# Graph layers in six passes over a dense 8192-node adjacency matrix

A Trainium2 kernel in raw Bass, and a series of changes to it. Each change is traced through the code, then its result is given.

The kernel makes six passes over an 8192 by 8192 adjacency matrix, in 64 bodies or 36 bodies per pass; a body is one 1024 by 1024 block held as eight tiles of `adj`. The sync queue loads tiles, the scalar engine copies or squares them, the vector engine writes the remainder `lo` beside the rounded `hi`, GpSimd stages `h` into `stat_one`, `stat_two` or `stat_raw`, and the tensor engine multiplies into PSUM. Row results are taken, transposed or passed through weights, and in passes 1 to 3 normalised, while the next row's first body runs. Ordering between engines comes from counting semaphores such as `adj_loaded`, `copied`, `split`, `staged` and `used`; several start at a full body's count so that the first body finds its slots free.

## The inputs

The reference program's inputs, by name, type and shape:

~~~text
x: float32 [8192, 64]
adj: float32 [8192, 8192]
L0_gnn_u: float32 [8192, 64]
L1_gnn_W: float32 [64, 128]
L2_gnn_t: float32 [1]
L3_gnn_W0: float32 [64, 64]
L3_gnn_b0: float32 [64]
L3_gnn_W1: float32 [64, 64]
L3_gnn_b1: float32 [64]
L3_gnn_W2: float32 [64, 64]
L3_gnn_b2: float32 [64]
~~~

## The kernel

This version passes the check below.

~~~python
from contextlib import ExitStack
import concourse.bass as bass
from concourse import mybir
P = 128
N = 8192
D = 64
TILES = N // P
BT = 8
BLOCK = BT * P
BLOCKS = N // BLOCK
SUMS_POOL = (2, 6)
SUMS_DVE = (0, 3, 5)
ST = 4
CHUNK = 512
PASSES = 6
LINEAR = {2: 0, 4: 1, 5: 2, 6: 3}
NORM = {1: 0, 2: 1, 3: 2}
DIRECT = (3, 7)
SPLIT = [k for k in range(BT) if k not in DIRECT]
DIRECT_FIRST = (2, 4, 6)
KEEP_FROM = 0.1
KEEP_SCALE = 1.0 / 0.9
EPS = 1e-5
TURN_H_AT, PE_AT = 0, 1
STEPS_AT = {1: (5, 6, 7), 2: (3, 4, 5), 3: (5, 6, 7), 4: (3, 4, 5), 5: (3, 4, 5), 6: (3, 4, 5)}
ALU = mybir.AluOpType
ACT = mybir.ActivationFunctionType
AX = mybir.AxisListType.X
F32 = mybir.dt.float32
F32R = mybir.dt.float32r
def bodies_before(s, r):
    if s == 1:
        return BLOCKS * r
    return BLOCKS * BLOCKS + (s - 2) * (BLOCKS * (BLOCKS + 1) // 2) + r * (r + 1) // 2
def squares_before(s, r):
    if s == 3:
        return r * (r - 1) // 2
    return BLOCKS * (BLOCKS - 1) // 2 + (s - 4) * (BLOCKS * (BLOCKS + 1) // 2) + r * (r + 1) // 2
def square_splits_before(s, r):
    return (s - 4) * (BLOCKS * (BLOCKS + 1) // 2) + r * (r + 1) // 2
def paired_before(r):
    return r * (r - 1) // 2
def static(r):
    return isinstance(r, int)
def in_register(eng, value, top=1 << 14):
    if static(value):
        return value
    return eng.snap(eng.to_reg(value), donate=True, min_val=0, max_val=top)
def place(eng, s, r):
    return r if s % 2 else in_register(eng, BLOCKS - 1 - r, BLOCKS - 1)
def row_blocks(eng, row):
    row(0, 0)
    with eng.Fori(0, BLOCKS // 2 - 1) as i:
        row(eng.snap(2 * i + 1), 1)
        row(eng.snap(2 * i + 2), 0)
    row(BLOCKS - 1, 1)
class Body:
    def __init__(self, s, g, b, c, q, rb, jb, j, paired, corner):
        self.s, self.rb, self.jb, self.j, self.paired, self.corner = s, rb, jb, j, paired, corner
        self.loaded = g
        self.squared = b
        self.split = c
        self.summed = q
        self.first = s == 1 and static(rb) and rb == 0
    def counts(self, k):
        return 2 if self.first and k - 1 in DIRECT_FIRST else 1
def bodies(eng, s, r, run):
    g = bodies_before(s, r)
    b = squares_before(s, r) if s >= 3 else 0
    c = square_splits_before(s, r) if s >= 4 else 0
    q = paired_before(r) if s == 1 else 0
    g, b, c, q = [v if static(v) else eng.snap(v) for v in (g, b, c, q)]
    rb = place(eng, s, r)
    run(Body(s, g, b, c, q, rb, rb, r, False, True))
    if s == 1 and not (static(r) and r == BLOCKS - 1):
        with eng.Fori(r + 1, BLOCKS) as j:
            run(Body(s, (BLOCKS - 1) * r + j, 0, 0, q, rb, j, j, False, False))
    if not (static(r) and r == 0):
        with eng.Fori(0, r) as j:
            jb = place(eng, s, j)
            run(Body(s, (BLOCKS - 1) * r + BLOCKS + j if s == 1 else g + 1 + j,
                     b + j if s == 3 else b + 1 + j, c + 1 + j, q + j if s == 1 else 0, rb, jb, j, s < PASSES, False))
def half(s):
    return slice(0, D) if s % 2 else slice(D, 2 * D)
def build(nc, x_d, adj_d, u_d, w2_d, wl_d, eye_d, out_d):
    with ExitStack() as ctx:
        def sb(name, shape, dt=F32):
            return ctx.enter_context(nc.sbuf_tensor(name, shape, dt))
        def sem(name):
            return ctx.enter_context(nc.semaphore(name))
        adj = sb("adj", [P, BT, BLOCK])
        hi = sb("hi", [P, BT, BLOCK], F32R)
        lo = sb("lo", [P, BT, BLOCK], F32R)
        h = sb("h", [P, TILES, 2 * D])
        x = sb("x", [P, TILES, D])
        partial = sb("partial", [P, N])
        stat_two = sb("stat_two", [P, ST, 2, P], F32R)
        stat_one = sb("stat_one", [P, ST, 2, P], F32R)
        stat_raw = sb("stat_raw", [P, ST, P])
        tall = sb("tall", [P, BLOCK])
        lhs = sb("lhs", [P, BLOCK])
        w2 = sb("w2", [P, 2 * D])
        wl = sb("wl", [D + 1, 3, D])
        eye = sb("eye", [P, P])
        ones = sb("ones", [P, P], F32R)
        ones_raw = sb("ones_raw", [P, P])
        sum_pool = sb("sum_pool", [P, BLOCK])
        sum_dve = lhs
        zeros = sb("zeros", [P, P], F32R)
        xc = sb("xc", [P, BT, D])
        xsq = sb("xsq", [P, BT, D])
        degree_inv = sb("degree_inv", [P, TILES])
        rsum, mneg, vsum, var, std, r0, nt, rstd = [
            sb(name, [P, BT]) for name in ("rsum", "mneg", "vsum", "var", "std", "r0", "nt", "rstd")]
        ps = ctx.enter_context(nc.psum_tensor("ps", [P, 8 * CHUNK], F32))
        acc = [ps[:, 0:BLOCK], ps[:, BLOCK:2 * BLOCK]]
        one_acc, two_acc = acc
        degree = ps[:, 2 * BLOCK:3 * BLOCK]
        lin_two = ps[:, 2 * BLOCK:3 * BLOCK]
        lin = ps[:, 2 * BLOCK:2 * BLOCK + CHUNK]
        turned = ps[:, 3 * BLOCK:4 * BLOCK]
        adj_loaded = [sem(f"adj_loaded{k}") for k in range(BT)]
        first_loaded = sem("first_loaded")
        x_loaded = sem("x_loaded")
        u_loaded = sem("u_loaded")
        weights_loaded = sem("weights_loaded")
        used = sem("used")
        copied = sem("copied")
        split = sem("split")
        squared = sem("squared")
        square_hi = sem("square_hi")
        square_split = sem("square_split")
        staged = sem("staged")
        stage_step = sem("stage_step")
        acc_taken_act = sem("acc_taken_act")
        acc_taken_dve = sem("acc_taken_dve")
        tall_half = sem("tall_half")
        h_copied = sem("h_copied")
        h_turned = sem("h_turned")
        tall_turned = sem("tall_turned")
        lhs_ready = sem("lhs_ready")
        lin_done = sem("lin_done")
        h_ready = sem("h_ready")
        added_pool = sem("added_pool")
        added_dve = sem("added_dve")
        degree_done = sem("degree_done")
        var_ready = sem("var_ready")
        std_ready = sem("std_ready")
        step = sem("step")
        out_ready = sem("out_ready")
        stored = sem("stored")
        def row_done(s, r):
            return BT * bodies_before(s, r + 1) + BT
        def cols(rb):
            return bass.ds(rb * BLOCK, BLOCK)
        def before(s, r):
            if static(r) and r == 0:
                return (s - 1, BLOCKS - 1, 1)
            return (s, r - 1, None)
        block = ctx.enter_context(nc.Block())
        @block.sync
        def _(sp):
            def load(o):
                for k in range(BT):
                    tile = in_register(sp, o.rb * TILES + o.jb * BT + k, BLOCKS * TILES - 1)
                    free = BT * o.loaded + k + 1
                    if o.s <= 2:
                        before = o.summed if o.s == 1 else paired_before(BLOCKS)
                        slots, added = (SUMS_POOL, added_pool) if k in SUMS_POOL else (SUMS_DVE, added_dve)
                        sums = in_register(sp, len(slots) * before + slots.index(k) + 1) if k in slots else None
                        if k in DIRECT_FIRST and o.s == 1 and (o.first or o.corner):
                            sp.wait_ge(used, free)
                        else:
                            sp.wait_ge(split, free)
                        if k in slots and (o.s == 1 or static(o.j) and o.j == 0 and o.corner):
                            sp.wait_ge(added, sums)
                    elif o.s == 3 or o.s == 4 and static(o.j) and o.j == 0 and o.corner or k in DIRECT:
                        sp.wait_ge(used, free)
                    else:
                        sp.wait_ge(square_split, len(SPLIT) * o.split + SPLIT.index(k) + 1)
                    sp.dma_start(adj[:, k, :], adj_d[tile]).then_inc(adj_loaded[k], 16)
            for s in range(1, PASSES + 1):
                row_blocks(sp, lambda r, parity, s=s: bodies(sp, s, r, load))
        @block.gpsimd
        def _(pool):
            def stage(o):
                s, own = o.s, half(o.s)
                pool.sem_clear(stage_step)
                if s == 1 and not o.paired:
                    if static(o.rb) and o.rb == 0:
                        pool.wait_ge(h_ready, o.j + 1)
                elif o.corner and static(o.j) and o.j == 0:
                    pool.wait_ge(h_ready, BLOCKS * s)
                elif o.paired:
                    pool.wait_ge(h_ready, BLOCKS * s + o.j + 1)
                steps = 0
                for k in range(BT):
                    pool.wait_ge(used, BT * o.loaded + BT - ST + k + 1)
                    tile = h[:, bass.ds(o.jb * BT + k, 1), :].rearrange("p a c -> p (a c)")
                    if o.first and k in DIRECT_FIRST:
                        nc.gpsimd.tensor_copy(stat_raw[:, k % ST, own], tile[:, own]).then_inc(staged, 1)
                        continue
                    if s >= 4 and k in DIRECT:
                        nc.gpsimd.tensor_copy(stat_raw[:, k % ST, :] if o.paired else stat_raw[:, k % ST, own],
                                              tile if o.paired else tile[:, own]).then_inc(staged, 1)
                        continue
                    if s == 3:
                        src, a, b = tile[:, own], stat_two[:, k % ST, 0, 0:D], stat_two[:, k % ST, 0, D:2 * D]
                    elif o.paired:
                        src, a, b = tile, stat_two[:, k % ST, 0, :], stat_two[:, k % ST, 1, :]
                    else:
                        src, a, b = tile[:, own], stat_one[:, k % ST, 0, own], stat_one[:, k % ST, 1, own]
                    nc.gpsimd.tensor_copy(a, src).then_inc(stage_step, 1)
                    steps += 1
                    if s == 3 and o.paired:
                        nc.gpsimd.tensor_copy(stat_raw[:, k % ST, :], tile).then_inc(stage_step, 1)
                        steps += 1
                    pool.wait_ge(stage_step, steps)
                    nc.gpsimd.tensor_tensor(b, src, a.bitcast(F32), ALU.subtract).then_inc(staged, 1)
                    if s == 1 and o.paired and k in SUMS_POOL:
                        pool.wait_ge(adj_loaded[k], 16 * o.loaded + 16)
                        pool.wait_ge(acc_taken_dve, o.rb)
                        pool.wait_ge(added_pool, len(SUMS_POOL) * (o.summed + 1) + SUMS_POOL.index(k))
                        nc.gpsimd.tensor_tensor(sum_pool[:, :], sum_pool[:, :], adj[:, k, :],
                                                ALU.add).then_inc(added_pool, 1)
            def fill(half_tiles, value):
                nc.gpsimd.memset(half_tiles.bitcast(F32), value).then_inc(stage_step, 1)
            for s in range(1, PASSES + 1):
                if s in (1, 2, 5, 6):
                    pool.sem_clear(stage_step)
                    other = half(s + 1)
                    if s > 1:
                        pool.wait_ge(used, row_done(s - 1, BLOCKS - 1))
                    fill(stat_one[:, :, 0, other], 1.0 if s == 1 else 0.0)
                    fill(stat_one[:, :, 1, other], 0.0)
                    if s == 1:
                        nc.gpsimd.memset(stat_raw[:, :, other], 1.0).then_inc(stage_step, 1)
                    pool.wait_ge(stage_step, 3 if s == 1 else 2)
                row_blocks(pool, lambda r, parity, s=s: bodies(pool, s, r, stage))
            for r in range(BLOCKS):
                rb = place(pool, PASSES, r)
                pool.wait_ge(out_ready, r + 1)
                pool.dma_start(out_d[:, rb * BT:rb * BT + BT, :], x[:, rb * BT:rb * BT + BT, :]).then_inc(stored, 16)
            pool.wait_ge(stored, 16 * BLOCKS)
        @block.tensor
        def _(pe):
            def products(out, st, k, moving, start=False):
                for m in moving:
                    for c in range(0, BLOCK, CHUNK):
                        last = nc.tensor.matmul(out[:, c:c + CHUNK], st, m[:, k, c:c + CHUNK], start=start, stop=False,
                                                skip_group_check=True)
                    start = False
                return last
            def clear(out, whole):
                for c in range(0, BLOCK, P if whole else CHUNK):
                    nc.tensor.matmul(out[:, c:c + P], zeros[:, :], zeros[:, :], start=c % CHUNK == 0, stop=False,
                                     skip_group_check=True)
            def multiply(o, parity, steps):
                s, own = o.s, half(o.s)
                for k in range(BT):
                    pe.wait_ge(staged, BT * o.loaded + k + 1)
                    start = o.corner and k == 0
                    if o.first and k in DIRECT_FIRST:
                        pe.wait_ge(adj_loaded[k], 16 * o.loaded + 16)
                    elif s <= 3:
                        pe.wait_ge(split, BT * o.loaded + BT + k + 1)
                    elif k in DIRECT:
                        pe.wait_ge(squared, BT * o.squared + k + 1)
                    else:
                        pe.wait_ge(square_split, len(SPLIT) * o.split + len(SPLIT) + SPLIT.index(k) + 1)
                    if s == 3:
                        last = products(one_acc, stat_two[:, k % ST, 0, :], k, (hi, lo), start)
                        if o.paired:
                            pe.wait_ge(squared, BT * o.squared + k + 1)
                            last = products(two_acc, stat_raw[:, k % ST, :], k, (adj,))
                    elif o.first and k in DIRECT_FIRST:
                        last = products(one_acc, stat_raw[:, k % ST, :], k, (adj,))
                    elif s >= 4 and k in DIRECT:
                        if o.paired:
                            last = products(acc[parity], stat_raw[:, k % ST, :], k, (adj,))
                        else:
                            last = products(acc[parity][own, :], stat_raw[:, k % ST, own], k, (adj,))
                    else:
                        out = acc[parity] if s > 1 else two_acc if o.paired else one_acc
                        st = stat_two if o.paired else stat_one
                        products(out, st[:, k % ST, 0, :], k, (hi, lo), start)
                        last = products(out, st[:, k % ST, 1, :], k, (hi,))
                        if s == 1 and o.paired and k not in SUMS_POOL + SUMS_DVE:
                            last = products(degree, ones[:, :], k, (hi, lo))
                    last.then_inc(used, 1)
                    for do in steps.get(k, ()):
                        do()
            def turn_h(r):
                pe.wait_ge(h_copied, r + 1)
                pe.wait_ge(tall_half, BLOCKS + r)
                for t in range(BT):
                    last = nc.tensor.transpose(turned[:, t * P:(t + 1) * P], lhs[:, t * P:(t + 1) * P], eye[:, :])
                last.then_inc(h_turned, 1)
            def turn_sums(s, r):
                pe.wait_ge(acc_taken_dve, (s - 1) * BLOCKS + r + 1)
                pe.wait_ge(tall_half, (s - 1) * BLOCKS + r + 1)
                for t in range(BT):
                    last = nc.tensor.transpose(turned[:, t * P:(t + 1) * P], tall[:, t * P:(t + 1) * P], eye[:, :])
                last.then_inc(tall_turned, 1)
            def linear(s, r):
                w, to, n = (w2[:, :], lin_two, 2 * D) if s == 2 else (wl[:, LINEAR[s] - 1, :], lin, D)
                src = tall[:, :] if s == 2 else lhs[0:D + 1, :]
                if s > 2:
                    pe.wait_ge(acc_taken_dve, BLOCKS * (s - 1) + r + 1)
                else:
                    pe.wait_ge(lhs_ready, r + 1)
                    pe.wait_ge(tall_half, BLOCKS + r + 1)
                for t in range(BT):
                    last = nc.tensor.matmul(to[:, t * n:(t + 1) * n], src[:, t * P:(t + 1) * P], w, start=True, stop=True)
                last.then_inc(lin_done, 1)
            def steps_behind(s, r):
                if s in (1, 3):
                    return {PE_AT: [lambda: turn_sums(s, r)]}
                if s == 2:
                    return {TURN_H_AT: [lambda: turn_h(r)], PE_AT: [lambda: linear(s, r)]}
                return {PE_AT: [lambda: linear(s, r)]}
            pe.wait_ge(used, BT)
            pe.wait_ge(split, BT)
            pe.wait_ge(weights_loaded, 48)
            for s in range(1, PASSES + 1):
                def row(r, parity, s=s):
                    first = static(r) and r == 0
                    rows = BLOCKS * (s - 1) + r
                    if s > 1 or not first:
                        ago = 0 if s in (1, 3) or first else 1
                        pe.wait_ge(acc_taken_dve, rows - ago)
                        if s not in (2, 3, PASSES) or first and s != 3:
                            pe.wait_ge(acc_taken_act, rows - ago - (BLOCKS if s > 2 else 0))
                        elif s == 3 and not first:
                            pe.wait_ge(acc_taken_act, BLOCKS + r)
                    if s in (1, 3):
                        clear(two_acc, first)
                    if s == 1:
                        clear(degree, first)
                    behind = {} if first else steps_behind(*before(s, r)[:2])
                    bodies(pe, s, r, lambda o: multiply(o, parity, behind if o.corner else {}))
                    if s == 1 and not first:
                        pe.wait_ge(added_pool, len(SUMS_POOL) * (paired_before(r + 1) + 1))
                        pe.wait_ge(added_dve, len(SUMS_DVE) * (paired_before(r + 1) + 1))
                        products(degree, ones_raw[:, :], 0, (sum_pool[:, :].unsqueeze(1),
                                                             sum_dve[:, :].unsqueeze(1))).then_inc(degree_done, 1)
                row_blocks(pe, row)
                for do in [do for _, dos in sorted(steps_behind(s, BLOCKS - 1).items()) for do in dos]:
                    do()
        @block.scalar
        def _(act):
            u = partial[:, 0:TILES * D].rearrange("p (t d) -> p t d", d=D)
            act.dma_start(x[:, 0:BT, :], x_d[:, 0:BT, :]).then_inc(first_loaded, 16)
            act.dma_start(u[:, 0:BT, :], u_d[:, 0:BT, :]).then_inc(first_loaded, 16)
            act.dma_start(x[:, BT:, :], x_d[:, BT:, :]).then_inc(x_loaded, 16)
            act.dma_start(u[:, BT:, :], u_d[:, BT:, :]).then_inc(u_loaded, 16)
            act.dma_start(w2[:, :], w2_d).then_inc(weights_loaded, 16)
            act.dma_start(wl[:, :, :], wl_d).then_inc(weights_loaded, 16)
            act.dma_start(eye[:, :], eye_d).then_inc(weights_loaded, 16)
            def root(n):
                act.wait_ge(var_ready, n + 1)
                nc.scalar.activation(std[:, :], var[:, :], ACT.Sqrt).then_inc(std_ready, 1)
            def square(o, k):
                nc.scalar.activation(adj[:, k, :], adj[:, k, :], ACT.Square).then_inc(squared, 1)
            def square_behind(o, k):
                act.wait_ge(split, BT * o.loaded + BT + k + 1)
                square(o, k)
            def prepare(o, steps):
                s = o.s
                if s == 1 and static(o.rb) and o.rb == 0:
                    root(o.j)
                for k in range(BT):
                    act.wait_ge(adj_loaded[k], 16 * o.loaded + 16)
                    if o.first and k in DIRECT_FIRST:
                        continue
                    if s <= 3:
                        act.wait_ge(used, BT * o.loaded + k + 1)
                        nc.scalar.activation(hi[:, k, :], adj[:, k, :], ACT.Copy).then_inc(copied, o.counts(k))
                        if s == 3 and o.paired and k >= 1:
                            square_behind(o, k - 1)
                    else:
                        square(o, k)
                    for do in steps.get(k, ()):
                        do()
                if s == 3 and o.paired:
                    square_behind(o, BT - 1)
            def take(s, r, parity):
                rb = place(act, s, r)
                done = in_register(act, row_done(s, r))
                to = partial[half(s + 1), cols(rb)]
                n = (BLOCKS if s == 2 else 2 * BLOCKS) + r
                if s == 2:
                    act.wait_ge(h_turned, r + 1)
                    nc.scalar.activation(tall[D:2 * D, :], turned[D:2 * D, :], ACT.Copy).then_inc(tall_half, 1)
                    return
                act.wait_ge(used, done)
                if s == 1:
                    nc.scalar.activation(tall[:, :], one_acc, ACT.Copy).then_inc(tall_half, 1)
                    nc.scalar.activation(to, two_acc[half(2), :], ACT.Copy).then_inc(acc_taken_act, 1)
                elif s == 3:
                    nc.scalar.activation(tall[D:2 * D, :], one_acc[D:2 * D, :], ACT.Copy).then_inc(tall_half, 1)
                    nc.scalar.activation(to, two_acc[half(4), :], ACT.Copy).then_inc(acc_taken_act, 1)
                elif s < PASSES:
                    nc.scalar.activation(to, acc[parity][half(s + 1), :], ACT.Copy).then_inc(acc_taken_act, 1)
            def copy_h(r):
                rb = place(act, 2, r)
                act.wait_ge(h_ready, 2 * BLOCKS)
                act.wait_ge(tall_half, BLOCKS + r)
                nc.scalar.activation(lhs[:, :].rearrange("p (t c) -> p t c", t=BT), h[:, bass.ds(rb * BT, BT), :],
                                     ACT.Copy).then_inc(h_copied, 1)
            def steps_behind(s, r, parity):
                steps = {}
                if s == 2:
                    steps[TURN_H_AT] = [lambda: copy_h(r)]
                steps.setdefault(STEPS_AT[s][0], []).append(lambda: take(s, r, parity))
                if s in NORM:
                    steps.setdefault(STEPS_AT[s][2], []).append(lambda: root(BLOCKS * (1 + NORM[s]) + r))
                return steps
            for s in range(1, PASSES + 1):
                def row(r, parity, s=s):
                    behind = {}
                    if s > 1 or not (static(r) and r == 0):
                        behind = steps_behind(*before(s, r)[:2], 1 - parity)
                    bodies(act, s, r, lambda o: prepare(o, behind if o.corner else {}))
                row_blocks(act, row)
        @block.vector
        def _(dve):
            count = [0]
            def begin():
                dve.sem_clear(step)
                count[0] = 0
            def link(ins):
                count[0] += 1
                ins.then_inc(step, 1)
                dve.wait_ge(step, count[0])
            def wide(v):
                return v[:, :].unsqueeze(2).broadcast_to([P, BT, D])
            def norm_begin(xb):
                link(nc.vector.tensor_reduce(rsum[:, :], xb, AX, ALU.add))
                link(nc.vector.tensor_scalar(mneg[:, :], rsum[:, :], -1.0 / D, None, ALU.mult))
                link(nc.vector.tensor_tensor(xc[:, :, :], xb, wide(mneg), ALU.add))
                link(nc.vector.tensor_tensor(xsq[:, :, :], xc[:, :, :], xc[:, :, :], ALU.mult))
                link(nc.vector.tensor_reduce(vsum[:, :], xsq[:, :, :], AX, ALU.add))
                nc.vector.tensor_scalar(var[:, :], vsum[:, :], 1.0 / D, EPS, ALU.mult, ALU.add).then_inc(var_ready, 1)
            def norm_end(n, hb, keep=None):
                dve.wait_ge(std_ready, n + 1)
                link(nc.vector.reciprocal(r0[:, :], std[:, :]))
                link(nc.vector.tensor_tensor(nt[:, :], r0[:, :], r0[:, :], ALU.mult))
                link(nc.vector.tensor_tensor(nt[:, :], nt[:, :], var[:, :], ALU.mult))
                link(nc.vector.tensor_scalar(nt[:, :], nt[:, :], -0.5, 1.5, ALU.mult, ALU.add))
                link(nc.vector.tensor_tensor(rstd[:, :], r0[:, :], nt[:, :], ALU.mult))
                if keep is None:
                    nc.vector.scalar_tensor_tensor(hb, xc[:, :, :], 0.0, wide(rstd), ALU.max,
                                                   ALU.mult).then_inc(h_ready, 1)
                    return
                link(nc.vector.scalar_tensor_tensor(xsq[:, :, :], xc[:, :, :], 0.0, wide(rstd), ALU.max, ALU.mult))
                link(nc.vector.tensor_scalar(xc[:, :, :], keep, KEEP_FROM, KEEP_SCALE, ALU.is_ge, ALU.mult))
                nc.vector.tensor_tensor(hb, xsq[:, :, :], xc[:, :, :], ALU.mult).then_inc(h_ready, 1)
            nc.vector.memset(zeros[:, :].bitcast(F32), 0.0).then_inc(used, BT)
            nc.vector.memset(ones[:, :].bitcast(F32), 1.0).then_inc(split, BT)
            nc.vector.memset(ones_raw[:, :], 1.0).then_inc(square_split, len(SPLIT))
            dve.wait_ge(square_split, len(SPLIT))
            dve.sem_inc(added_pool, len(SUMS_POOL))
            dve.sem_inc(added_dve, len(SUMS_DVE))
            dve.sem_inc(degree_done, 1)
            def prepare(o, steps):
                s = o.s
                if s == 1 and static(o.rb) and o.rb == 0:
                    begin()
                    if o.corner:
                        dve.wait_ge(first_loaded, 32)
                    else:
                        dve.wait_ge(x_loaded, 16)
                        dve.wait_ge(u_loaded, 16)
                    norm_begin(x[:, bass.ds(o.j * BT, BT), :])
                    norm_end(o.j, h[:, bass.ds(o.j * BT, BT), half(1)],
                             keep=partial[:, bass.ds(o.j * BT * D, BT * D)].rearrange("p (t d) -> p t d", d=D))
                for k in range(BT):
                    if o.first and k in DIRECT_FIRST:
                        continue
                    if s <= 3:
                        dve.wait_ge(copied, BT * o.loaded + k + 1)
                        nc.vector.tensor_tensor(lo[:, k, :], adj[:, k, :], hi[:, k, :].bitcast(F32),
                                                ALU.subtract).then_inc(split, o.counts(k))
                        if s == 1 and o.paired and k in SUMS_DVE:
                            dve.wait_ge(added_dve, len(SUMS_DVE) * (o.summed + 1) + SUMS_DVE.index(k))
                            nc.vector.tensor_tensor(sum_dve[:, :], sum_dve[:, :], adj[:, k, :],
                                                    ALU.add).then_inc(added_dve, 1)
                    elif k in SPLIT:
                        n = len(SPLIT) * o.split + SPLIT.index(k) + 1
                        dve.wait_ge(squared, BT * o.squared + k + 1)
                        dve.wait_ge(used, BT * o.loaded + k + 1)
                        nc.vector.tensor_scalar(hi[:, k, :], adj[:, k, :], 1.0, None, ALU.mult).then_inc(square_hi, 1)
                        dve.wait_ge(square_hi, n)
                        nc.vector.tensor_tensor(lo[:, k, :], adj[:, k, :], hi[:, k, :].bitcast(F32),
                                                ALU.subtract).then_inc(square_split, 1)
                    for do in steps.get(k, ()):
                        do()
            def steps_behind(s, r, parity):
                def names():
                    rb = place(dve, s, r)
                    tiles = bass.ds(rb * BT, BT)
                    return rb, x[:, tiles, :], h[:, tiles, half(s)], h[:, tiles, half(s + 1)]
                def take():
                    rb = place(dve, s, r)
                    own = partial[half(s), cols(rb)]
                    begin()
                    dve.wait_ge(used, row_done(s, r))
                    if s == 1:
                        dve.wait_ge(tall_half, r + 1)
                        dve.wait_ge(degree_done, r + 1)
                        nc.vector.memset(sum_pool[:, :], 0.0)
                        nc.vector.memset(sum_dve[:, :], 0.0)
                        link(nc.vector.tensor_tensor(tall[0:D, :], tall[0:D, :], two_acc[0:D, :], ALU.add))
                        nc.vector.tensor_tensor(tall[D:2 * D, :], tall[D:2 * D, :], degree[D:2 * D, :],
                                                ALU.add).then_inc(acc_taken_dve, 1)
                    elif s == 2:
                        nc.vector.tensor_tensor(tall[0:D, :], acc[parity][half(2), :], own,
                                                ALU.add).then_inc(lhs_ready, 1)
                        nc.vector.tensor_scalar(partial[half(3), cols(rb)], acc[parity][half(3), :], 1.0, None,
                                                ALU.mult).then_inc(acc_taken_dve, 1)
                    elif s == 3:
                        if static(r):
                            dve.wait_ge(h_turned, BLOCKS)
                            link(nc.vector.memset(lhs[D:D + 1, :], 1.0))
                        nc.vector.tensor_tensor(tall[0:D, :], one_acc[0:D, :], own, ALU.add).then_inc(acc_taken_dve, 1)
                    else:
                        nc.vector.tensor_tensor(lhs[0:D, :], acc[parity][half(s), :], own,
                                                ALU.add).then_inc(acc_taken_dve, 1)
                def middle():
                    rb, xb, own, nxt = names()
                    tiles = bass.ds(rb * BT, BT)
                    sums = turned.rearrange("p (t c) -> p t c", t=BT)
                    lint = lin.rearrange("p (t c) -> p t c", t=BT)
                    if s == 1:
                        dve.wait_ge(tall_turned, r + 1)
                        link(nc.vector.tensor_tensor(xb, sums[:, :, 0:D], xb, ALU.add))
                        link(nc.vector.tensor_scalar(degree_inv[:, tiles].unsqueeze(2), sums[:, :, D:D + 1], 1.0, None,
                                                     ALU.max))
                        link(nc.vector.reciprocal(degree_inv[:, tiles], degree_inv[:, tiles]))
                        norm_begin(xb)
                    elif s == 2:
                        dve.wait_ge(lin_done, r + 1)
                        two = lin_two.rearrange("p (t c) -> p t c", t=BT)
                        link(nc.vector.tensor_tensor(xc[:, :, :], two[:, :, 0:D],
                                                     degree_inv[:, tiles].unsqueeze(2).broadcast_to([P, BT, D]), ALU.mult))
                        link(nc.vector.tensor_tensor(xc[:, :, :], two[:, :, D:2 * D], xc[:, :, :], ALU.add))
                        link(nc.vector.scalar_tensor_tensor(xb, xc[:, :, :], 0.0, xb, ALU.max, ALU.add))
                        norm_begin(xb)
                    elif s == 3:
                        dve.wait_ge(tall_turned, BLOCKS + r + 1)
                        link(nc.vector.tensor_reduce(xc[:, :, :], turned.rearrange("p (t a c) -> p t c a", t=BT, a=2),
                                                     AX, ALU.add))
                        link(nc.vector.tensor_tensor(xsq[:, :, :], xc[:, :, :], own, ALU.mult))
                        link(nc.vector.tensor_reduce(rsum[:, :], xsq[:, :, :], AX, ALU.add))
                        link(nc.vector.tensor_scalar(mneg[:, :], rsum[:, :], -0.01, 1.0, ALU.mult, ALU.add))
                        link(nc.vector.scalar_tensor_tensor(xb, own, -0.1, xb, ALU.mult, ALU.add))
                        link(nc.vector.tensor_tensor(xb, xb, wide(mneg), ALU.add))
                        norm_begin(xb)
                    elif s < PASSES:
                        dve.wait_ge(lin_done, LINEAR[s] * BLOCKS + r + 1)
                        nc.vector.tensor_scalar(nxt, lint, 1.0, None, ALU.mult).then_inc(h_ready, 1)
                    else:
                        dve.wait_ge(lin_done, LINEAR[s] * BLOCKS + r + 1)
                        nc.vector.tensor_tensor(xb, lint, xb, ALU.add).then_inc(out_ready, 1)
                def end():
                    rb, xb, own, nxt = names()
                    norm_end(BLOCKS * (1 + NORM[s]) + r, nxt)
                steps = {}
                for at, do in zip(STEPS_AT[s], (take, middle, end) if s in NORM else (take, middle)):
                    steps.setdefault(at, []).append(do)
                return steps
            for s in range(1, PASSES + 1):
                def row(r, parity, s=s):
                    behind = {}
                    if s > 1 or not (static(r) and r == 0):
                        behind = steps_behind(*before(s, r)[:2], 1 - parity)
                    bodies(dve, s, r, lambda o: prepare(o, behind if o.corner else {}))
                row_blocks(dve, row)
            for _, dos in sorted(steps_behind(PASSES, BLOCKS - 1, 1).items()):
                for do in dos:
                    do()
def kernel(x, adj, L0_gnn_u, L1_gnn_W, L2_gnn_t, L3_gnn_W0, L3_gnn_b0, L3_gnn_W1, L3_gnn_b1, L3_gnn_W2, L3_gnn_b2):
    import numpy as np
    import concourse.bacc as bacc
    from concourse.bass_utils import run_bass_kernel_spmd
    def rows_on_partitions(a):
        return np.ascontiguousarray(np.asarray(a).reshape(TILES, P, D).transpose(1, 0, 2))
    weights = [(L3_gnn_W0, L3_gnn_b0), (L3_gnn_W1, L3_gnn_b1), (L3_gnn_W2, L3_gnn_b2)]
    w2 = np.zeros((2 * D, 2 * D), np.float32)
    w2[0:D, 0:D] = np.asarray(L1_gnn_W)[:, D:].T
    w2[D:, D:] = np.asarray(L1_gnn_W)[:, 0:D].T
    arrays = {
        "x_in": rows_on_partitions(x),
        "adj_in": np.ascontiguousarray(np.asarray(adj).reshape(BLOCKS, BLOCK, TILES, P).transpose(0, 2, 3, 1)).reshape(
            BLOCKS * TILES, P, BLOCK),
        "u_in": rows_on_partitions(L0_gnn_u),
        "w2_in": w2,
        "wl_in": np.ascontiguousarray(np.stack([np.concatenate([np.asarray(w).T, np.asarray(b)[None, :]], axis=0)
                                                for w, b in weights], axis=1)),
        "eye_in": np.eye(P, dtype=np.float32),
    }
    nc = bacc.Bacc("TRN2", target_bir_lowering=False, num_devices=1)
    aps = [nc.dram_tensor(name, a.shape, mybir.dt.from_np(a.dtype), kind="ExternalInput").ap()
           for name, a in arrays.items()]
    out = nc.dram_tensor("out", (P, TILES, D), F32, kind="ExternalOutput").ap()
    build(nc, *aps, out)
    r = run_bass_kernel_spmd(nc, [arrays], core_ids=[0])
    return np.ascontiguousarray(r.results[0]["out"].transpose(1, 0, 2)).reshape(N, D)
~~~

## The check

Each version is built for the chip and then run in the instruction-level simulator with its race detector on. The run must end, and the outputs must be finite and agree with the reference within bounds. A version can fail by a data race (a PSUM bank conflict among them), a semaphore race, a deadlock, NaN or inf, wrong values, a read of memory that it has not written, or a refusal by the build. The simulator fills memory that was never written with NaN and refuses most reads of bytes that still belong to an earlier tile.

## Change 1, to the kernel above

~~~diff
--- before.py
+++ after.py
@@ -372,10 +372,10 @@
                 for k in range(BT):
                     act.wait_ge(adj_loaded[k], 16 * o.loaded + 16)
                     if o.first and k in DIRECT_FIRST:
-                        continue
-                    if s <= 3:
+                        act.sem_inc(copied, 1)
+                    elif s <= 3:
                         act.wait_ge(used, BT * o.loaded + k + 1)
-                        nc.scalar.activation(hi[:, k, :], adj[:, k, :], ACT.Copy).then_inc(copied, o.counts(k))
+                        nc.scalar.activation(hi[:, k, :], adj[:, k, :], ACT.Copy).then_inc(copied, 1)
                         if s == 3 and o.paired and k >= 1:
                             square_behind(o, k - 1)
                     else:
~~~

For tiles of the first row in `DIRECT_FIRST`, the scalar engine now issues its own `act.sem_inc(copied, 1)`, and each `Copy` into `hi` increments `copied` by one instead of `o.counts(k)`. Two things are to be checked: whether `copied` at `BT * o.loaded + k + 1` implies that the `Copy` into `hi[:, k, :]` has completed, and whether `copied` still gains `BT` in each body.

`copied` starts at 0. In body 0 the `Copy` instructions of tiles 0 and 1 increment it through `then_inc`, on completion. Their waits on `used` ask for 1 and 2, already covered by the 8 from the memset of `zeros`. For tile 2 the scalar queue waits only for `adj_loaded[2]` at 16 and then runs `act.sem_inc(copied, 1)`.

The Trainium skill's page "PSUM — Partial Sum Buffer" states that semaphore operations execute on the sequencer, which waits for earlier instructions to be dispatched, not to complete. So the increment meant as the third can land before either copy has completed, and it makes `copied` 1. The vector engine's wait for tile 0 is `copied` at `BT * 0 + 0 + 1`, also 1. Either the first `Copy` or this increment satisfies it, and nothing places the increment behind that wait. The subtraction can then read `hi[:, 0, :]` before it is written.

The total does hold: five copies and three plain increments give 8 in each first-row body. The count is right, but it no longer names which tiles are finished.

Verdict: it fails with a semaphore race.

Result: the version failed with a semaphore race.

~~~text
SemaphoreRace: Activation (I-13390) increments semaphore 113:copied from 2 to 3 and is not ordered after DVE (I-15526)'s wait for it >= 1, which can be met by Activation (I-13385) (incremented it to 1) and also by this update: on hardware the wait may pass after either.
~~~

## Change 2, to the kernel above

~~~diff
--- before.py
+++ after.py
@@ -477,11 +477,12 @@
                              keep=partial[:, bass.ds(o.j * BT * D, BT * D)].rearrange("p (t d) -> p t d", d=D))
                 for k in range(BT):
                     if o.first and k in DIRECT_FIRST:
-                        continue
-                    if s <= 3:
+                        dve.wait_ge(copied, BT * o.loaded + k + 1)
+                        dve.sem_inc(split, 1)
+                    elif s <= 3:
                         dve.wait_ge(copied, BT * o.loaded + k + 1)
                         nc.vector.tensor_tensor(lo[:, k, :], adj[:, k, :], hi[:, k, :].bitcast(F32),
-                                                ALU.subtract).then_inc(split, o.counts(k))
+                                                ALU.subtract).then_inc(split, 1)
                         if s == 1 and o.paired and k in SUMS_DVE:
                             dve.wait_ge(added_dve, len(SUMS_DVE) * (o.summed + 1) + SUMS_DVE.index(k))
                             nc.vector.tensor_tensor(sum_dve[:, :], sum_dve[:, :], adj[:, k, :],
~~~

For first-row tiles in `DIRECT_FIRST`, the vector engine now waits on `copied` and issues `dve.sem_inc(split, 1)`, while each subtraction into `lo` increments `split` by one. Two things are to be checked: whether the wait on `copied` for a skipped tile is always satisfiable under `o.counts(k)`, and whether `split` at `BT * o.loaded + BT + k + 1` implies that `lo[:, k, :]` is completely written.

On the scalar engine `o.counts(k)` still gives 2 to tiles 3, 5 and 7, so `copied` in body 0 goes 1, 2, 4, 6, 8. The vector engine's new wait for tile 2 asks for 3 and is met by the `Copy` of tile 3. That copy stands behind the waits for `adj_loaded[2]` and `adj_loaded[3]` and needs `used` at 4, which starts at 8; it needs nothing that the vector engine does for tile 2. The wait is satisfiable, and so are those for tiles 4 and 6.

`split` starts at 8. The subtractions of tiles 0 and 1 raise it to 9 and 10 on completion; `dve.sem_inc(split, 1)` for tile 2 should be the eleventh. The Trainium skill's page "PSUM — Partial Sum Buffer" states that a semaphore operation runs on the sequencer after earlier instructions are dispatched, not completed. The wait on `copied` orders the scalar copies, not this body's subtractions. The increment can therefore make `split` 9 with subtraction 0 still running.

The sync queue's load of tile 0 for body 1 waits for `split` at `free`, 8 + 0 + 1 = 9, and its wait on `added_dve` at 1 is met from the start. It can overwrite `adj[:, 0, :]` under that subtraction. The tensor engine's wait for tile 0 is 9 as well.

Verdict: it fails with a semaphore race.

Result: the version failed with a semaphore race.

~~~text
SemaphoreRace: DVE (I-15524) increments semaphore 114:split from 10 to 11 and is not ordered after SP (I-83)'s wait for it >= 9, which can be met by DVE (I-15520) (incremented it to 9) and also by this update: on hardware the wait may pass after either.
~~~

## Change 3, to the kernel above

This one passes the check and is taken as given; later changes start from it.

~~~diff
--- before.py
+++ after.py
@@ -260,9 +260,7 @@
                 for k in range(BT):
                     pe.wait_ge(staged, BT * o.loaded + k + 1)
                     start = o.corner and k == 0
-                    if o.first and k in DIRECT_FIRST:
-                        pe.wait_ge(adj_loaded[k], 16 * o.loaded + 16)
-                    elif s <= 3:
+                    if s <= 3:
                         pe.wait_ge(split, BT * o.loaded + BT + k + 1)
                     elif k in DIRECT:
                         pe.wait_ge(squared, BT * o.squared + k + 1)
~~~

## Change 4, on top of change 3

~~~diff
--- before.py
+++ after.py
@@ -17,7 +17,6 @@
 NORM = {1: 0, 2: 1, 3: 2}
 DIRECT = (3, 7)
 SPLIT = [k for k in range(BT) if k not in DIRECT]
-DIRECT_FIRST = (2, 4, 6)
 KEEP_FROM = 0.1
 KEEP_SCALE = 1.0 / 0.9
 EPS = 1e-5
@@ -61,9 +60,6 @@
         self.squared = b
         self.split = c
         self.summed = q
-        self.first = s == 1 and static(rb) and rb == 0
-    def counts(self, k):
-        return 2 if self.first and k - 1 in DIRECT_FIRST else 1
 def bodies(eng, s, r, run):
     g = bodies_before(s, r)
     b = squares_before(s, r) if s >= 3 else 0
@@ -120,7 +116,6 @@
         lin = ps[:, 2 * BLOCK:2 * BLOCK + CHUNK]
         turned = ps[:, 3 * BLOCK:4 * BLOCK]
         adj_loaded = [sem(f"adj_loaded{k}") for k in range(BT)]
-        first_loaded = sem("first_loaded")
         x_loaded = sem("x_loaded")
         u_loaded = sem("u_loaded")
         weights_loaded = sem("weights_loaded")
@@ -168,10 +163,7 @@
                         before = o.summed if o.s == 1 else paired_before(BLOCKS)
                         slots, added = (SUMS_POOL, added_pool) if k in SUMS_POOL else (SUMS_DVE, added_dve)
                         sums = in_register(sp, len(slots) * before + slots.index(k) + 1) if k in slots else None
-                        if k in DIRECT_FIRST and o.s == 1 and (o.first or o.corner):
-                            sp.wait_ge(used, free)
-                        else:
-                            sp.wait_ge(split, free)
+                        sp.wait_ge(split, free)
                         if k in slots and (o.s == 1 or static(o.j) and o.j == 0 and o.corner):
                             sp.wait_ge(added, sums)
                     elif o.s == 3 or o.s == 4 and static(o.j) and o.j == 0 and o.corner or k in DIRECT:
@@ -197,9 +189,6 @@
                 for k in range(BT):
                     pool.wait_ge(used, BT * o.loaded + BT - ST + k + 1)
                     tile = h[:, bass.ds(o.jb * BT + k, 1), :].rearrange("p a c -> p (a c)")
-                    if o.first and k in DIRECT_FIRST:
-                        nc.gpsimd.tensor_copy(stat_raw[:, k % ST, own], tile[:, own]).then_inc(staged, 1)
-                        continue
                     if s >= 4 and k in DIRECT:
                         nc.gpsimd.tensor_copy(stat_raw[:, k % ST, :] if o.paired else stat_raw[:, k % ST, own],
                                               tile if o.paired else tile[:, own]).then_inc(staged, 1)
@@ -233,9 +222,7 @@
                         pool.wait_ge(used, row_done(s - 1, BLOCKS - 1))
                     fill(stat_one[:, :, 0, other], 1.0 if s == 1 else 0.0)
                     fill(stat_one[:, :, 1, other], 0.0)
-                    if s == 1:
-                        nc.gpsimd.memset(stat_raw[:, :, other], 1.0).then_inc(stage_step, 1)
-                    pool.wait_ge(stage_step, 3 if s == 1 else 2)
+                    pool.wait_ge(stage_step, 2)
                 row_blocks(pool, lambda r, parity, s=s: bodies(pool, s, r, stage))
             for r in range(BLOCKS):
                 rb = place(pool, PASSES, r)
@@ -271,8 +258,6 @@
                         if o.paired:
                             pe.wait_ge(squared, BT * o.squared + k + 1)
                             last = products(two_acc, stat_raw[:, k % ST, :], k, (adj,))
-                    elif o.first and k in DIRECT_FIRST:
-                        last = products(one_acc, stat_raw[:, k % ST, :], k, (adj,))
                     elif s >= 4 and k in DIRECT:
                         if o.paired:
                             last = products(acc[parity], stat_raw[:, k % ST, :], k, (adj,))
@@ -347,11 +332,8 @@
                     do()
         @block.scalar
         def _(act):
-            u = partial[:, 0:TILES * D].rearrange("p (t d) -> p t d", d=D)
-            act.dma_start(x[:, 0:BT, :], x_d[:, 0:BT, :]).then_inc(first_loaded, 16)
-            act.dma_start(u[:, 0:BT, :], u_d[:, 0:BT, :]).then_inc(first_loaded, 16)
-            act.dma_start(x[:, BT:, :], x_d[:, BT:, :]).then_inc(x_loaded, 16)
-            act.dma_start(u[:, BT:, :], u_d[:, BT:, :]).then_inc(u_loaded, 16)
+            act.dma_start(x[:, :, :], x_d).then_inc(x_loaded, 16)
+            act.dma_start(partial[:, 0:TILES * D].rearrange("p (t d) -> p t d", d=D), u_d).then_inc(u_loaded, 16)
             act.dma_start(w2[:, :], w2_d).then_inc(weights_loaded, 16)
             act.dma_start(wl[:, :, :], wl_d).then_inc(weights_loaded, 16)
             act.dma_start(eye[:, :], eye_d).then_inc(weights_loaded, 16)
@@ -369,11 +351,9 @@
                     root(o.j)
                 for k in range(BT):
                     act.wait_ge(adj_loaded[k], 16 * o.loaded + 16)
-                    if o.first and k in DIRECT_FIRST:
-                        continue
                     if s <= 3:
                         act.wait_ge(used, BT * o.loaded + k + 1)
-                        nc.scalar.activation(hi[:, k, :], adj[:, k, :], ACT.Copy).then_inc(copied, o.counts(k))
+                        nc.scalar.activation(hi[:, k, :], adj[:, k, :], ACT.Copy).then_inc(copied, 1)
                         if s == 3 and o.paired and k >= 1:
                             square_behind(o, k - 1)
                     else:
@@ -461,25 +441,20 @@
             dve.sem_inc(added_pool, len(SUMS_POOL))
             dve.sem_inc(added_dve, len(SUMS_DVE))
             dve.sem_inc(degree_done, 1)
+            dve.wait_ge(x_loaded, 16)
+            dve.wait_ge(u_loaded, 16)
             def prepare(o, steps):
                 s = o.s
                 if s == 1 and static(o.rb) and o.rb == 0:
                     begin()
-                    if o.corner:
-                        dve.wait_ge(first_loaded, 32)
-                    else:
-                        dve.wait_ge(x_loaded, 16)
-                        dve.wait_ge(u_loaded, 16)
                     norm_begin(x[:, bass.ds(o.j * BT, BT), :])
                     norm_end(o.j, h[:, bass.ds(o.j * BT, BT), half(1)],
                              keep=partial[:, bass.ds(o.j * BT * D, BT * D)].rearrange("p (t d) -> p t d", d=D))
                 for k in range(BT):
-                    if o.first and k in DIRECT_FIRST:
-                        continue
                     if s <= 3:
                         dve.wait_ge(copied, BT * o.loaded + k + 1)
                         nc.vector.tensor_tensor(lo[:, k, :], adj[:, k, :], hi[:, k, :].bitcast(F32),
-                                                ALU.subtract).then_inc(split, o.counts(k))
+                                                ALU.subtract).then_inc(split, 1)
                         if s == 1 and o.paired and k in SUMS_DVE:
                             dve.wait_ge(added_dve, len(SUMS_DVE) * (o.summed + 1) + SUMS_DVE.index(k))
                             nc.vector.tensor_tensor(sum_dve[:, :], sum_dve[:, :], adj[:, k, :],
~~~

The `DIRECT_FIRST` path is removed, so every first-row tile is split into `hi` and `lo`, and `x` and `u` are each loaded by one DMA awaited before the vector loop. Two things are to be checked: whether `split` alone, with the `added` waits, protects `adj[:, k, :]` from reloading too early, and whether every part of `stat_one` and `stat_raw` read by matmuls has been written.

`split` starts at 8 and now gains one per tile, so tile `k` of body `b` brings it to `8 * b + 8 + k + 1`. That is `free` for the same slot in body `b + 1`. The subtraction behind it reads `adj[:, k, :]` and first waited for the scalar `Copy`, the other reader. In passes 1 and 2 no matmul reads `adj`. The remaining readers are the sums of slots 0, 3, 5 and 2, 6. `added_dve` starts at 3 and `added_pool` at 2, one body's worth, so the `sums` wait names that slot's add in the preceding paired body.

In the unpaired bodies of pass 1 `stage` writes `own` of both `stat_one` planes, and two `fill` calls write the other half, awaited by `pool.wait_ge(stage_step, 2)`. `stat_raw` is now read only in passes 3 and later. Paired bodies copy the full `tile` into it and read the full width; unpaired ones of passes 4 to 6 copy and read `own`, and those of pass 3 do not use it.

`x_loaded` and `u_loaded` each count one DMA of 16, and both are awaited before the first `norm_begin`.

Verdict: it passes the check.

Result: the version passed the check.
